# A change to a kernel

A Trainium2 kernel in Tile. Each change is traced through the code before it is run; then its result is given, and at the end why.

## The inputs

From the reference program:

~~~python
kernel_name = 'mk_flamingo_gated_d2_seqx_r2_d0c4ad'
~~~

The reference program's inputs, by name, type and shape:

~~~text
x: float32 [4, 1024, 1024]
ctx_2048: float32 [4, 1024, 1024]
g_xattn: float32 [2]
g_ffn: float32 [2]
L0_ffn_weight: float32 [1024, 1024]
L0_ffn_norm_weight: float32 [1024]
L1_ffn_router_w: float32 [1024, 8]
L1_ffn_Wa: float32 [8, 1024, 128]
L1_ffn_Wb: float32 [8, 128, 1024]
~~~

## The kernel

This version passes the check below. Parts that the changes do not touch are left out, as marked.

~~~python
import math
from contextlib import ExitStack
import concourse.bass as bass
import concourse.tile as tile
from concourse import bass_isa, mybir
from concourse.ap import dram_disjoint_views
from concourse.masks import make_identity, make_upper_triangular
from concourse._compat import with_exitstack
F32 = mybir.dt.float32
BF16 = mybir.dt.bfloat16
I32 = mybir.dt.int32
U32 = mybir.dt.uint32
# ... lines 13 to 16 left out
PSUM = bass.MemoryType.PSUM
DRAM = bass.MemoryType.DRAM
P = 128
D = 1024
NB = D // P
HALF = 512
NE = 8
TOP_K = 2
NC = 2 * NE
ORDERED = {
    mybir.EngineType.PE, mybir.EngineType.DVE, mybir.EngineType.Activation, mybir.EngineType.Pool,
}
W_COL, K_COL, B_COL, XW = D, D + 2, D + 3, D + 4
# ... lines 30 to 38 left out
MAGIC = 1.5 * 2.0**23
# ... lines 40 to 42 left out
def flamingo_kernel(
# ... lines 44 to 48 left out
    g_xattn: bass.AP,
    g_ffn: bass.AP,
    w_t: bass.AP,
    gamma: bass.AP,
    w_router: bass.AP,
    wa: bass.AP,
    wb: bass.AP,
    out: bass.AP,
):
    nc = tc.nc
    B, S, _ = x.shape
    NT = B * S // P
    TPB = S // P
# ... lines 62 to 64 left out
    const = ctx.enter_context(tc.tile_pool(name="const", bufs=1))
    small = ctx.enter_context(tc.tile_pool(name="small", bufs=4))
    dram = ctx.enter_context(tc.tile_pool(name="dram", bufs=1, space=DRAM))
    ident = const.tile([P, P], F32, name="ident")
    make_identity(nc, ident)
# ... lines 70 to 76 left out
    nc.gpsimd.memset(neg_magic, -MAGIC)
# ... lines 78 to 84 left out
    nc.sync.dma_start(gamma_sb, gamma.partition_broadcast(P))
    mean_all = const.tile([P, NT], F32, name="mean_all")
    a_all = const.tile([P, NT], F32, name="a_all")
    amax_all = const.tile([P, NT], F32, name="amax_all")
    w0T = const.tile([P, NB, D], BF16, name="w0T")
    w_scale = const.tile([P, 1], F32, name="w_scale")
    NTOK = NT * P
    LIST = NTOK // P
# ... lines 93 to 98 stand in the diff
    x1_dram = [dram.tile([P, D], F32, name=f"x1_{t}", tag=f"x1_{t}") for t in range(NT)]
    def power(dst, src, exponent):
        nc.gpsimd.tensor_tensor(dst, src, exponent, ALU.pow)
    def mean_var(src, name):
        st = small.tile([P, 2, 6], F32, tag="st", name=f"st_{name}")
        for j in range(2):
            nc.vector.bn_stats(st[:, j, :], src[:, j * HALF : (j + 1) * HALF])
        mv = small.tile([P, 2], F32, tag="mv", name=f"mv_{name}")
        nc.vector.bn_aggr(mv, st.rearrange("p a b -> p (a b)"))
        return mv
    def rsqrt_var(mv, name):
        ve = small.tile([P, 1], F32, tag="ve", name=f"ve_{name}")
        nc.vector.tensor_scalar(ve, mv[:, 1:2], LN_EPS, None, ALU.add)
# ... lines 112 to 114 left out
    def normalize(dst, src, mv, rstd, name, scale=1.0):
        if scale != 1.0:
            k = small.tile([P, 1], F32, tag="lnk", name=f"lnk_{name}")
            nc.vector.tensor_scalar(k, rstd, scale, None, ALU.mult)
        else:
            k = rstd
        nb = small.tile([P, 1], F32, tag="lnb", name=f"lnb_{name}")
        nc.vector.tensor_scalar(nb, mv[:, 0:1], k, -1.0, ALU.mult, ALU.mult)
        nc.scalar.activation(dst, src, AF.Identity, bias=nb, scale=k)
    def cols(k):
        return slice(k * P, (k + 1) * P)
    with ExitStack() as s1:
        w1 = s1.enter_context(tc.tile_pool(name="w1", bufs=2))
        wqp = s1.enter_context(tc.tile_pool(name="wqp", bufs=4))
        ps_t = s1.enter_context(tc.tile_pool(name="ps_t", bufs=2, space=PSUM))
        ps_m = s1.enter_context(tc.tile_pool(name="ps_m", bufs=3, space=PSUM))
# ... lines 131 to 133 left out
        NH = HALF // P
# ... lines 135 to 137 left out
        def total(src, name, mean=None, func=AF.Copy):
            tot = small.tile([P, 1], F32, tag=f"tot{func == AF.Copy}", name=f"tot_{name}")
            if mean is None:
                nc.scalar.activation(junk(), src, func, accum_out=tot)
# ... lines 142 to 144 left out
        class Fp8:
            def scales(self, amax, eps):
# ... lines 147 to 149 left out
                self.up = small.tile([P, NB], F32, tag=f"up{name[0]}", name=f"up_{name}")
# ... lines 151 to 154 left out
                self.down = small.tile([P, NB], F32, tag=f"down{name[0]}", name=f"down_{name}")
# ... lines 156 to 178 left out
        class Media(Fp8):
            def __init__(self, t):
                self.t, self.name = t, f"w{t}"
# ... lines 182 to 184 left out
            def range(self):
                rmax = small.tile([P, NB], F32, tag="rmaxw", name=f"rmax_{self.name}")
                nc.vector.tensor_reduce(
                    rmax, self.c.rearrange("p (b k) -> p b k", k=P), AX.X, ALU.max,
                    apply_absolute_value=True,
                )
                self.amax = small.tile([P, NB], F32, tag="bmax", name=f"bmax_{self.name}")
                nc.gpsimd.partition_all_reduce(self.amax, rmax, P, RED.max)
# ... lines 193 to 195 left out
            def quantize(self):
                self.scales(self.amax, W_EPS)
                self.round(self.c, self.size)
                b, hf, j = self.t // TPB, self.t % TPB // NH, self.t % NH
                if j == 0:
                    wqs[b, hf] = wqp.tile([P, NB, HALF], F32, tag="wq", name=f"wq_{b}_{hf}")
# ... lines 202 to 209 left out
        class Rows(Fp8):
            def __init__(self, t):
                self.t, self.name = t, f"x{t}"
# ... lines 213 to 227 left out
            def normalize(self):
                t = self.t
                nb = small.tile([P, 1], F32, tag="nba", name=f"nb_a{t}")
                nc.vector.tensor_scalar(nb, self.mu, self.rstd, -1.0, ALU.mult, ALU.mult)
                self.h = w1.tile([P, D], F32, tag="h", name=f"h_{t}")
                nc.scalar.activation(self.h, self.x, AF.Identity, bias=nb, scale=self.rstd)
                self.size = w1.tile([P, D], BF16, tag="sizex", name=f"size_{self.name}")
                nc.scalar.activation(self.size, self.x, AF.Abs, bias=nb, scale=self.rstd)
            def range(self):
                self.amax = small.tile([P, NB], F32, tag="amaxx", name=f"amax_{self.name}")
                nc.vector.tensor_reduce(
                    self.amax, self.h.rearrange("p (b k) -> p b k", k=P), AX.X, ALU.max,
                    apply_absolute_value=True,
                )
# ... lines 242 to 247 left out
            def transpose(self):
                self.pt = []
                for g in range(2):
                    pt = ps_t.tile([P, 4, P], F32, tag="pt", name=f"ptx_{self.t}_{g}")
                    for j in range(4):
                        nc.tensor.transpose(pt[:, j, :], self.hd[:, 4 * g + j, :], ident)
                    self.pt.append(pt)
            def take(self):
                self.hT = w1.tile([P, NB, P], F32, tag="hT", name=f"hT_{self.t}")
                for g in range(2):
                    nc.scalar.copy(self.hT[:, 4 * g : 4 * g + 4, :], self.pt[g])
# ... lines 259 to 325 left out
        rows = [Rows(t) for t in range(NT)]
# ... lines 327 to 329 left out
        def step(t):
            near, new, ahead, past = (at(rows, t + i) for i in (1, 2, 3, -1))
# ... lines 332 to 372 left out
            last = t - (NT - TPB)
# ... lines 374 to 389 left out
        with tc.manual_schedule(engines=ORDERED):
# ... lines 391 to 406 left out
            for t in range(1, TPB):
# ... lines 408 to 414 left out
                if t == 2:
                    stats(rows[1])
                elif t == 3:
                    rows[2].load()
                    rows[3].load()
                elif t == 5:
                    rows[1].range()
                    rows[1].quantize()
                    stats(rows[2])
            for t in range(NT):
                step(t)
            rows[NT - 1].residual()
            rows[NT - 1].spread()
            rows[NT - 1].factor()
            rows[NT - 1].extreme()
# ... lines 430 to 437 left out
    aq_all = const.tile([P, NT], F32, name="aq_all")
# ... lines 439 to 442 left out
    before = const.tile([P, P], BF16, name="before")
    make_upper_triangular(nc, before, 1.0, diag=False)
    ones16 = const.tile([P, P], BF16, name="ones16")
    nc.gpsimd.memset(ones16, 1.0)
    unit_i = const.tile([P, NU], I32, name="unit_i")
    nc.gpsimd.iota(unit_i, pattern=[[1, NU]], base=0, channel_multiplier=0)
    unit_f = const.tile([P, NU], F32, name="unit_f")
    nc.vector.tensor_copy(unit_f, unit_i)
    class_f = unit_f[:, 0:NC]
    token = const.tile([P, NT], I32, name="token")
    nc.gpsimd.iota(token, pattern=[[P, NT]], base=0, channel_multiplier=1)
    seen = const.tile([P, NC], BF16, name="seen")
    nc.gpsimd.memset(seen, 0.0)
# ... lines 456 to 468 stand in the diff
    )
    nc.sync.dma_start(list_dram[NROW : NROW + 1, :], nowhere[0:1, 0:P])
    zero = w2.tile([P, XW], F32, tag="u", name="zero", bufs=1)
# ... lines 472 to 478 stand in the diff
        nc.sync.dma_start(xs[t][:, 0:D], x1_dram[t])
    def load_keys(t):
        kvs[t] = w2.tile([P, D], F32, tag="kv", name=f"kv_{t}")
        nc.sync.dma_start(kvs[t], mr[t])
    def load_values(t):
        vTs[t] = w2.tile([P, NB, P], F32, tag="vT", name=f"vT_{t}")
        nc.sync.dma_start(vTs[t].rearrange("p k j -> p (k j)"), vr[t])
    def load_router():
        nc.sync.dma_start(wr_sb, w_router.rearrange("(k p) e -> p k e", p=P))
    def load_expert(e):
        nc.sync.dma_start(wa_sb[:, e, :, :], wa[e].rearrange("(k p) r -> p k r", p=P))
    def halves(hf):
        return slice(hf * HALF, (hf + 1) * HALF)
    class BitLinear:
        def __init__(self, t):
            self.t, self.x = t, xs[t][:, 0:D]
        def scale(self):
            t = self.t
            self.u = w2.tile([P, D], F32, tag="u", name=f"u2_{t}", bufs=1)
            nc.vector.scalar_tensor_tensor(
                self.u, self.x, mean_all[:, t : t + 1], gamma_sb, ALU.subtract, ALU.mult
# ... lines 500 to 505 left out
        def quantize(self):
            nc.vector.tensor_scalar(self.u, self.u, QN, MAGIC, ALU.max, ALU.add)
            self.q = w2.tile([P, D], BF16, tag="q16", name=f"q16_{self.t}", bufs=1)
            nc.scalar.activation(self.q, self.u, AF.Identity, bias=neg_magic)
        def transpose(self):
            self.pt = ps_t.tile([P, NB, P], BF16, tag="pt", name=f"ptq_{self.t}")
            for k in range(NB):
                nc.tensor.transpose(self.pt[:, k, :], self.q[:, k * P : (k + 1) * P], ident16)
            self.qT = w2.tile([P, NB, P], BF16, tag="qT16", name=f"qT16_{self.t}", bufs=1)
            nc.scalar.copy(self.qT, self.pt)
        def product(self, hf):
            cols = halves(hf)
            po = ps_a.tile([P, HALF], F32, tag="acc", name=f"f0_{self.t}_{hf}")
            for k in range(NB):
                nc.tensor.matmul(
                    po, self.qT[:, k, :], w0T[:, k, cols],
                    start=(k == 0), stop=(k == NB - 1),
                )
            self.po = po
        def add(self, hf):
            cols = halves(hf)
            nc.vector.scalar_tensor_tensor(
                self.x[:, cols], self.po, f0_scale, self.x[:, cols], ALU.mult, ALU.add
            )
        def moments(self):
            self.mv = mean_var(self.x, f"c{self.t}")
            self.rstd = rsqrt_var(self.mv, f"c{self.t}")
# ... lines 533 to 538 left out
        def queries(self):
            t = self.t
            qs[t] = w2.tile([P, D], F32, tag="q", name=f"q_{t}")
            nc.scalar.activation(qs[t], self.x, AF.Identity, bias=self.nb, scale=self.k)
    class Softmax:
        def __init__(self, t, mb):
            self.t, self.mb, self.name = t, mb, f"{t}_{mb}"
        def scores(self):
            t, mb, kv = self.t, self.mb, kvs[self.t]
            sc = ps_s.tile([P, D], F32, tag="sc", name=f"sc_{self.name}")
            for nh in range(2):
                nc.tensor.matmul(
                    sc[:, halves(nh)], qs[t][:, mb * P : (mb + 1) * P], kv[:, halves(nh)],
# ... lines 552 to 554 left out
            nc.vector.tensor_reduce(nmax, sc, AX.X, ALU.max, negate=True)
            self.rden = small.tile([P, 1], F32, tag="rden", name=f"rden_{self.name}")
            self.e = w2.tile([P, D], F32, tag="e", name=f"e_{self.name}", bufs=3)
            self.den = small.tile([P, 1], F32, tag="den", name=f"den_{self.name}")
            nc.scalar.activation(self.e, sc, AF.Exp, bias=nmax, accum_out=self.den)
        def total(self):
            nc.vector.reciprocal(self.rden, self.den)
        def weights(self):
            nc.scalar.activation(self.e, self.e, AF.Copy, scale=self.rden)
# ... lines 564 to 576 stand in the diff
                            eT[32 * q : 32 * q + 32, i, :, :],
                            sq[32 * i : 32 * i + 32, q, :, :, :].rearrange(
                                "a k j b -> a k (j b)"
                            ),
                        )
                eTs[t, hf] = eT
    sqs, eTs, avs = {}, {}, {}
    def attend(t, hf, piece):
        if piece == 0:
            avs[t] = ps_v.tile([P, HALF], F32, tag="av", name=f"av_{t}_{hf}")
        eT, po = eTs[t, hf], avs[t]
        for k in (2 * piece, 2 * piece + 1):
            nc.tensor.matmul(
                po.rearrange("p (j i b) -> p j i b", j=4, i=4),
                vTs[t][:, k, :],
                eT[:, :, k, :].rearrange("p i (j b) -> p j i b", j=4),
                start=(k == 0), stop=(k == NB - 1),
            )
    def attended(t, hf):
        cols, x = halves(hf), xs[t]
        nc.vector.scalar_tensor_tensor(
            x[:, cols], avs[t], tg_x1, x[:, cols], ALU.mult, ALU.add
        )
    class Route:
        def __init__(self, t):
            self.t, self.x = t, xs[t]
        def moments(self):
            t = self.t
            self.mv = mean_var(self.x, f"d{t}")
            ve = small.tile([P, 1], F32, tag="ve", name=f"ve_d{t}")
            nc.vector.tensor_scalar(ve, self.mv[:, 1:2], LN_EPS, None, ALU.add)
            self.rstd = self.x[:, K_COL : K_COL + 1]
            power(self.rstd, ve, neg_half)
            self.nrm = small.tile([P, 1], F32, tag="nrm", name=f"nrm_{t}")
            nc.gpsimd.tensor_scalar(
                self.nrm, self.mv[:, 1:2], self.rstd, self.rstd, ALU.mult, ALU.mult
            )
            power(self.nrm, self.nrm, half_c)
            nc.gpsimd.tensor_scalar(
                self.nrm, self.nrm, math.sqrt(D), NORM_EPS, ALU.mult, ALU.max
            )
        def normalize(self):
            t = self.t
            nb = self.x[:, B_COL : B_COL + 1]
            nc.vector.tensor_scalar(nb, self.mv[:, 0:1], self.rstd, -1.0, ALU.mult, ALU.mult)
            self.h = w2.tile([P, D], F32, tag="h", name=f"hm_{t}", bufs=1)
            nc.scalar.activation(
                self.h, self.x[:, 0:D], AF.Identity, bias=nb, scale=self.rstd
            )
        def transpose(self, g):
            if g == 0:
                self.hT = w2.tile([P, NB, P], F32, tag="mT", name=f"hmT_{self.t}", bufs=1)
            self.pt = ps_t.tile([P, 4, P], F32, tag="pt", name=f"pt_hmT_{self.t}_{g}")
            for j in range(4):
                k = 4 * g + j
                nc.tensor.transpose(
                    self.pt[:, j, :], self.h[:, k * P : (k + 1) * P], ident
                )
        def take(self, g):
            nc.scalar.copy(self.hT[:, 4 * g : 4 * g + 4, :], self.pt)
        def logits(self):
            self.pr = ps_a.tile([P, NE], F32, tag="acc", name=f"pr_{self.t}")
            for k in range(NB):
                nc.tensor.matmul(
                    self.pr, self.hT[:, k, :], wr_sb[:, k, :],
                    start=(k == 0), stop=(k == NB - 1),
                )
        def softmax(self):
            t = self.t
            nc.vector.reciprocal(self.nrm, self.nrm)
            lg = small.tile([P, NE], F32, tag="lg", name=f"lg_{t}")
            nc.vector.tensor_scalar(lg, self.pr, self.nrm, None, ALU.mult)
            lmax = small.tile([P, 1], F32, tag="lmax", name=f"lmax_{t}")
            nc.vector.tensor_reduce(lmax, lg, AX.X, ALU.max, negate=True)
            self.pe = small.tile([P, NE], F32, tag="pe", name=f"pe_{t}")
            self.den = small.tile([P, 1], F32, tag="rsum", name=f"rsum_{t}")
            nc.scalar.activation(self.pe, lg, AF.Exp, bias=lmax, accum_out=self.den)
        def choose(self):
# ... lines 655 to 659 left out
            idx = small.tile([P, 8], U32, tag="idx", name=f"idx_{t}")
            nc.vector.max_index(idx, top, pe)
            idf = small.tile([P, TOP_K], F32, tag="idf", name=f"idf_{t}")
            nc.vector.tensor_copy(idf, idx[:, 0:TOP_K])
            wsum = small.tile([P, 1], F32, tag="wsum", name=f"wsum_{t}")
            nc.vector.tensor_tensor(wsum, top[:, 0:1], top[:, 1:2], ALU.add)
# ... lines 666 to 668 left out
            nc.vector.tensor_scalar(rw[:, 2:3], top[:, 0:1], wsum, tg_f1, ALU.mult, ALU.mult)
            i0, i1 = idf[:, 0:1], idf[:, 1:2]
            rise = small.tile([P, 2], F32, tag="rise", name=f"rise_{t}")
            nc.gpsimd.tensor_scalar(rise[:, 0:1], i0, i1, None, ALU.is_lt)
            nc.gpsimd.tensor_scalar(rise[:, 1:2], i0, i1, None, ALU.is_gt)
            kept = small.tile([P, 2], F32, tag="kept", name=f"kept_{t}")
            nc.gpsimd.tensor_scalar(kept, rw[:, 0:2], rise[:, 0:1], None, ALU.mult)
# ... lines 676 to 682 stand in the diff
            nc.gpsimd.tensor_scalar(self.cls[:, 1:2], i0, i1, float(NE), ALU.max, ALU.add)
        def classify(self):
            self.oh = small.tile([P, NC], BF16, tag="oh", name=f"oh_{self.t}")
            for i in range(TOP_K):
                part = slice(i * NE, (i + 1) * NE)
                nc.vector.tensor_scalar(
                    self.oh[:, part], class_f[:, part], self.cls[:, i : i + 1], None,
                    ALU.is_equal,
                )
        def count(self):
            self.pk = ps_t.tile([P, NC], F32, tag="pt", name=f"pk_{self.t}")
            nc.tensor.matmul(self.pk, ones16, seen, start=True, stop=False)
            nc.tensor.matmul(self.pk, before, self.oh, start=False, stop=True)
        def enlist(self):
            t = self.t
            ahead = small.tile([P, NC], F32, tag="ahead", name=f"ahead_{t}")
            nc.vector.tensor_tensor(ahead, self.pk, self.oh, ALU.mult)
            nc.vector.tensor_tensor(seen, seen, self.oh, ALU.add)
            rank = small.tile([P, TOP_K], F32, tag="rank", name=f"rank_{t}")
            nc.vector.tensor_reduce(
                rank, ahead.rearrange("p (i e) -> p i e", i=TOP_K), AX.X, ALU.add
            )
            self.slot = small.tile([P, TOP_K], I32, tag="slot", name=f"slot_{t}")
            nc.vector.scalar_tensor_tensor(
                self.slot, self.cls, float(NTOK), rank, ALU.mult, ALU.add
            )
        def send(self):
# ... lines 710 to 716 stand in the diff
                )
    def step(t, mb, before):
        now = Softmax(t, mb) if 0 <= t < NT else None
        lin, lin2 = lins.get(t + 1), lins.get(t + 2)
        done = t - 1 if 0 < t <= NT else None
        route, listed = routes.get(t - 2), routes.get(t - 3)
        if route and mb == 3:
            route.transpose(0)
            route.take(0)
        if now:
            now.scores()
        if before:
            before.turn()
        if now:
            now.total()
            now.weights()
        if mb == 0:
            if listed:
                listed.count()
            if route:
                attended(t - 2, 1)
                route.moments()
        elif mb == 1:
            if lin:
                lin.product(1)
            if route:
                route.normalize()
            if listed:
                listed.enlist()
            if lin2:
                lin2.scale()
        elif mb == 2:
            if listed:
                listed.send()
            if lin:
                lin.add(1)
            if lin2:
                lin2.clip()
        elif mb == 3:
            if route:
                route.transpose(1)
                route.take(1)
            if lin:
                lin.moments()
        elif mb == 4:
            if done is not None:
                attended(done, 0)
            if lin2:
                lin2.quantize()
        elif mb == 5:
# ... lines 767 to 769 left out
            if route:
                route.softmax()
        elif mb == 6:
            if route:
                route.choose()
        elif mb == 7:
            if route:
                route.classify()
            if lin2:
                lin2.add(0)
        if done is not None:
            attend(done, mb // 4, mb % 4)
            if mb == 7:
                routes[done] = Route(done)
        if mb == 4 and route:
            route.logits()
        elif mb == 5 and lin2:
            lin2.transpose()
        elif mb == 6 and lin2:
            lin2.product(0)
        if mb == 0 and 0 <= t < NT:
            load_values(t)
        if mb == 2 and t + 3 < NT:
            load_rows(t + 3)
            lins[t + 3] = BitLinear(t + 3)
        if mb == 3 and 0 <= t + 1 < NT:
            load_keys(t + 1)
        if mb == 4 and t == 0:
            load_router()
# ... lines 799 to 942 stand in the diff
                )
# ... lines 944 to 987 stand in the diff
]
_OUTS = [((4, 1024, 1024), "float32")]
def kernel(**inputs):
    import numpy as _np
    import concourse.bacc as _bacc
    import concourse.tile as _tile
    from concourse import mybir as _mybir
# ... lines 995 to 1001 left out
    for name in _INS:
        a = _np.ascontiguousarray(inputs[name])
        arrays[f"in_{name}_dram"] = a
        args.append(
            nc.dram_tensor(
                f"in_{name}_dram", a.shape, _mybir.dt.from_np(a.dtype), kind="ExternalInput"
            ).ap()
        )
    for i, (shape, dtype) in enumerate(_OUTS):
        dt = _mybir.dt.from_np(_np.dtype(dtype))
        args.append(nc.dram_tensor(f"out_{i}_dram", shape, dt, kind="ExternalOutput").ap())
# ... lines 1013 to 1016 left out
~~~

## The check

Each version is built for the chip and then run in the instruction-level simulator with its race detector on. The run must end, and the outputs must be finite and agree with the reference within bounds. A version can fail by a data race, a semaphore race, a deadlock, NaN or inf, wrong values, a read of memory that it has not written, or a refusal by the build. The simulator fills memory that was never written with NaN and refuses most reads of bytes that still belong to an earlier tile. Tile gives a tile its slot at its first write; tiles of one tag take their slots in the order in which the code first writes them, while other ready work may be reordered; a deadlock over slots is found when the kernel is built.

## Change 1, to the kernel above

~~~diff
--- before.py
+++ after.py
@@ -93,6 +93,9 @@
     NROW = NC * LIST
     NS = (NTOK + (NE - 1) * (P - 1)) // P
     NU = 2 * NS
+    LATE = 3
+    EARLY = 12
+    assert EARLY <= ((NT - LATE) * P - (NE - 1) * (P - 1)) // P
     x3_dram = dram.tile([NTOK + 1, XW], F32, name="x3")
     x4_dram = dram.tile([NTOK + 1, D], F32, name="x4")
     list_dram = dram.tile([NROW + 1, P], I32, name="lists")
@@ -456,13 +459,15 @@
     wts = ctx.enter_context(tc.tile_pool(name="wts", bufs=1))
     wa_sb = wts.tile([P, NE, NB, P], F32, name="wa_sb")
     wr_sb = wts.tile([P, NB, NE], F32, name="wr_sb")
-    s2 = ExitStack()
-    w2 = s2.enter_context(tc.tile_pool(name="w2", bufs=2))
-    ps_s = s2.enter_context(tc.tile_pool(name="ps_s", bufs=2, space=PSUM))
-    ps_t = s2.enter_context(tc.tile_pool(name="ps_t2", bufs=1, space=PSUM))
-    ps_v = s2.enter_context(tc.tile_pool(name="ps_v", bufs=2, space=PSUM))
-    ps_a = s2.enter_context(tc.tile_pool(name="ps_a", bufs=1, space=PSUM))
-    nowhere = w2.tile([P, NROW], I32, tag="sq", name="nowhere")
+    eT_wb = wts.tile([P, 2, NE // 2 * D], F32, name="eT_wb")
+    eT_all = eT_wb.rearrange("p h (i k j) -> p h i k j", i=4, k=NB)
+    wb_sb = eT_wb.rearrange("p h (e d) -> p (h e) d", d=D)
+    w2 = ctx.enter_context(tc.tile_pool(name="w2", bufs=2))
+    ps_s = ctx.enter_context(tc.tile_pool(name="ps_s", bufs=2, space=PSUM))
+    ps_t = ctx.enter_context(tc.tile_pool(name="ps_t2", bufs=1, space=PSUM))
+    ps_v = ctx.enter_context(tc.tile_pool(name="ps_v", bufs=2, space=PSUM))
+    ps_a = ctx.enter_context(tc.tile_pool(name="ps_a", bufs=1, space=PSUM))
+    nowhere = w2.tile([P, NROW], I32, tag="kv", name="nowhere")
     nc.gpsimd.memset(nowhere, NTOK)
     nc.sync.dma_start(
         list_dram[0:NROW, :].rearrange("(p a) b -> p (a b)", p=P), nowhere
@@ -472,7 +477,10 @@
     nc.gpsimd.memset(zero, 0.0)
     nc.sync.dma_start(x3_dram[NTOK : NTOK + 1, :], zero[0:1, :])
     nc.sync.dma_start(x4_dram[NTOK : NTOK + 1, :], zero[0:1, 0:D])
-    lists = dram_disjoint_views(list_dram, TOP_K)
+    lists = dram_disjoint_views(list_dram, 2 * TOP_K)
+    x3_parts = dram_disjoint_views(x3_dram, 2)
+    def late(t):
+        return int(t >= NT - LATE)
     xs, kvs, qs, vTs = {}, {}, {}, {}
     def load_rows(t):
         xs[t] = w2.tile([P, XW], F32, tag="x", name=f"y_{t}", bufs=6)
@@ -564,13 +572,16 @@
         def turn(self):
             t, hf, j = self.t, self.mb // 4, self.mb % 4
             if j == 0:
-                sqs[t] = w2.tile([P, 4, NB, 4, 32], F32, tag="sq", name=f"sq_{t}_{hf}")
+                sq = w2.tile([P, 4, XW], F32, tag="sq", name=f"sq_{t}_{hf}")
+                sqs[t] = sq.rearrange("p i m -> p (i m)")[:, 0 : 4 * D].rearrange(
+                    "p (q k j b) -> p q k j b", q=4, k=NB, j=4
+                )
             sq = sqs[t]
             nc.vector.transpose(
                 sq[:, :, :, j, :], self.e.rearrange("p (k q a) -> p q k a", k=NB, q=4)
             )
             if j == 3:
-                eT = w2.tile([P, 4, NB, P], F32, tag="eT", name=f"eT_{t}_{hf}")
+                eT = eT_all[:, hf]
                 for i in range(4):
                     for q in range(4):
                         nc.sync.dma_start(
@@ -676,7 +687,7 @@
             moved = small.tile([P, 2], F32, tag="moved", name=f"moved_{t}")
             nc.gpsimd.tensor_scalar(moved, rw[:, 1:3], rise[:, 1:2], None, ALU.mult)
             nc.gpsimd.tensor_tensor(self.x[:, W_COL : W_COL + 2], kept, moved, ALU.add)
-            nc.sync.dma_start(x3_dram[t * P : (t + 1) * P, :], self.x)
+            nc.sync.dma_start(x3_parts[late(t)][t * P : (t + 1) * P, :], self.x)
             self.cls = small.tile([P, TOP_K], F32, tag="cls", name=f"cls_{t}")
             low = self.cls[:, 0:1]
             nc.gpsimd.tensor_scalar(low, i0, i1, None, ALU.min)
@@ -710,7 +721,7 @@
             t = self.t
             for i in range(TOP_K):
                 nc.gpsimd.indirect_dma_start(
-                    lists[i].rearrange("r c -> (r c)").unsqueeze(1),
+                    lists[2 * late(t) + i].rearrange("r c -> (r c)").unsqueeze(1),
                     bass.IndirectOffsetOnAxis(ap=self.slot[:, i : i + 1], axis=0),
                     token[:, t : t + 1],
                     None,
@@ -799,144 +810,184 @@
         elif mb == 4 and 0 < t <= NE:
             load_expert(t - 1)
         return now
-    lins, now, routes = {}, None, {}
-    load_rows(0)
-    lins[0] = BitLinear(0)
-    with tc.manual_schedule(engines=ORDERED):
-        for t in range(-2, NT + 3):
-            for mb in range(NB):
-                now = step(t, mb, now)
-    s2.close()
-    plan = ctx.enter_context(tc.tile_pool(name="plan", bufs=1))
-    wb_sb = plan.tile([P, NE, D], F32, name="wb_sb")
-    for e in range(NE):
-        nc.sync.dma_start(wb_sb[:, e, :], wb[e])
-    idx = plan.tile([P, NU], I32, name="idx")
-    experts = plan.tile([1, NU], I32, name="experts")
-    with ExitStack() as s3:
-        p3 = s3.enter_context(tc.tile_pool(name="p3", bufs=1))
-        ps_p = s3.enter_context(tc.tile_pool(name="ps_p", bufs=1, space=PSUM))
-        def column(name, n=1, dtype=F32, rows=NC):
-            return p3.tile([rows, n], dtype, name=name)
-        upto = column("upto", NC, BF16)
-        make_upper_triangular(nc, upto, 1.0, diag=True)
-        nc.gpsimd.memset(upto[0:NE, NE:NC], 0.0)
-        row_i = column("row_i", dtype=I32, rows=NU)
-        nc.gpsimd.iota(row_i, pattern=[[1, 1]], base=0, channel_multiplier=1)
-        row_f = column("row_f", rows=NU)
-        nc.vector.tensor_copy(row_f, row_i)
-        kind_i, expert_i = column("kind_i", dtype=I32), column("expert_i", dtype=I32)
-        nc.vector.tensor_scalar(kind_i, row_i[0:NC, :], 3, None, ALU.arith_shift_right)
-        nc.vector.tensor_scalar(expert_i, row_i[0:NC, :], NE - 1, None, ALU.bitwise_and)
-        kind = column("kind")
-        nc.vector.tensor_copy(kind, kind_i)
-        vals = column("vals", 3)
-        nc.vector.tensor_copy(vals[:, 1:2], expert_i)
-        nc.vector.memset(vals[:, 2:3], 1.0)
-        count = ps_p.tile([NC, 1], F32, name="count")
-        nc.tensor.matmul(count, seen, ones16[:, 0:1], start=True, stop=True)
-        units = column("units")
-        nc.vector.tensor_scalar(
-            units, count, 1.0 / P, (P - 1) / (2.0 * P), ALU.mult, ALU.add
-        )
-        nc.vector.tensor_scalar(units, units, MAGIC, MAGIC, ALU.add, ALU.subtract)
-        units16 = column("units16", dtype=BF16)
-        nc.vector.tensor_copy(units16, units)
-        ends_ps = ps_p.tile([NC, 1], F32, name="ends_ps")
-        nc.tensor.matmul(ends_ps, upto, units16, start=True, stop=True)
-        ends = column("ends")
-        nc.vector.scalar_tensor_tensor(ends, kind, float(NS), ends_ps, ALU.mult, ALU.add)
-        starts = column("starts")
-        nc.vector.tensor_tensor(starts, ends, units, ALU.subtract)
-        nc.vector.tensor_scalar(
-            vals[:, 0:1], row_f[0:NC, :], float(LIST), starts, ALU.mult, ALU.subtract
-        )
-        of = column("of", NU)
-        nc.vector.tensor_scalar(of, unit_f[0:NC, :], starts, None, ALU.is_ge)
-        nc.vector.scalar_tensor_tensor(
-            of, unit_f[0:NC, :], ends, of, ALU.is_lt, ALU.mult
-        )
-        er = ps_p.tile([1, NU], F32, name="er")
-        nc.tensor.matmul(er, vals[:, 1:2], of, start=True, stop=True)
-        nc.vector.tensor_copy(experts, er)
-        got = ps_p.tile([NU, 3], F32, name="got")
-        nc.tensor.matmul(got, of, vals, start=True, stop=True)
-        rest = column("rest", rows=NU)
-        nc.vector.tensor_scalar(rest, row_f, float(NROW), None, ALU.subtract)
-        base = column("base", rows=NU)
-        nc.vector.tensor_copy(base, got[:, 0:1])
-        rows_f = column("rows_f", rows=NU)
-        nc.vector.scalar_tensor_tensor(rows_f, got[:, 2:3], rest, base, ALU.mult, ALU.add)
-        rows = column("rows", dtype=I32, rows=NU)
-        nc.vector.tensor_scalar(rows, rows_f, float(NROW), None, ALU.add)
-        lists_i = column("lists_i", P, I32, rows=NU)
-        nc.gpsimd.indirect_dma_start(
-            lists_i, None, list_dram[:, :], bass.IndirectOffsetOnAxis(ap=rows[:, :1], axis=0)
-        )
-        lists_f = column("lists_f", P, rows=NU)
-        nc.vector.tensor_copy(lists_f, lists_i)
-        pl = ps_p.tile([P, NU], F32, name="pl")
-        nc.tensor.transpose(pl, lists_f, ident[0:NU, 0:NU])
-        nc.vector.tensor_copy(idx, pl)
-    w3 = ctx.enter_context(tc.tile_pool(name="w3", bufs=2))
-    ps_d = ctx.enter_context(tc.tile_pool(name="ps_d", bufs=2, space=PSUM))
-    ps_t3 = ctx.enter_context(tc.tile_pool(name="ps_t3", bufs=2, space=PSUM))
-    ps_u = ctx.enter_context(tc.tile_pool(name="ps_u", bufs=2, space=PSUM))
+    plans = ctx.enter_context(tc.tile_pool(name="plans", bufs=1))
+    upto = plans.tile([NC, NC], BF16, name="upto")
+    make_upper_triangular(nc, upto, 1.0, diag=True)
+    nc.gpsimd.memset(upto[0:NE, NE:NC], 0.0)
+    row_i = plans.tile([P, 1], I32, name="row_i")
+    nc.gpsimd.iota(row_i, pattern=[[1, 1]], base=0, channel_multiplier=1)
+    row_f = plans.tile([P, 1], F32, name="row_f")
+    nc.vector.tensor_copy(row_f, row_i)
+    kind = plans.tile([NC, 1], F32, name="kind")
+    nc.vector.tensor_scalar(kind, row_f[0:NC, :], float(NE), None, ALU.is_ge)
+    ecol = plans.tile([NC, 1], F32, name="ecol")
+    nc.vector.scalar_tensor_tensor(
+        ecol, kind, -float(NE), row_f[0:NC, :], ALU.mult, ALU.add
+    )
+    expert = plans.tile([NC, P], F32, name="expert")
+    nc.gpsimd.memset(expert, 0.0)
+    nc.vector.tensor_scalar(expert, expert, ecol, None, ALU.add)
+    class Plan:
+        def __init__(self, name, n, classes, earlier=None):
+            self.name, self.n, self.nc, self.earlier = name, n, classes, earlier
+            self.idx = self.tile("idx", P, n, I32)
+            self.experts = self.tile("experts", 1, n, I32)
+        def tile(self, name, rows, cols=1, dtype=F32):
+            return plans.tile([rows, cols], dtype, name=f"{name}_{self.name}")
+        def measure(self):
+            n, e = self.nc, self.earlier
+            count = ps_a.tile([n, 1], F32, tag="acc", name=f"count_{self.name}")
+            nc.tensor.matmul(count, seen[:, 0:n], ones16[:, 0:1], start=True, stop=True)
+            half = (P - 1) / (2.0 * P)
+            u = self.tile("units", n)
+            nc.vector.tensor_scalar(u, count, 1.0 / P, half if e else -half, ALU.mult, ALU.add)
+            nc.vector.tensor_scalar(u, u, MAGIC, MAGIC, ALU.add, ALU.subtract)
+            if e:
+                nc.vector.tensor_tensor(u[0 : e.nc, :], u[0 : e.nc, :], e.taken, ALU.subtract)
+            self.units = u
+            self.units16 = self.tile("units16", n, dtype=BF16)
+            nc.vector.tensor_copy(self.units16, u)
+        def place(self):
+            n, e = self.nc, self.earlier
+            ends_ps = ps_a.tile([n, 1], F32, tag="acc", name=f"ends_ps_{self.name}")
+            nc.tensor.matmul(ends_ps, upto[0:n, 0:n], self.units16, start=True, stop=True)
+            ends, starts = self.tile("ends", n), self.tile("starts", n)
+            nc.vector.scalar_tensor_tensor(
+                ends, kind[0:n, :], float(NS - EARLY), ends_ps, ALU.mult, ALU.add
+            )
+            nc.vector.tensor_tensor(starts, ends, self.units, ALU.subtract)
+            self.vals = self.tile("vals", n, 2)
+            nc.vector.memset(self.vals[:, 1:2], 1.0)
+            nc.vector.tensor_scalar(
+                self.vals[:, 0:1], row_f[0:n, :], float(LIST), starts, ALU.mult, ALU.subtract
+            )
+            if e:
+                nc.vector.tensor_tensor(
+                    self.vals[0 : e.nc, 0:1], self.vals[0 : e.nc, 0:1], e.taken, ALU.add
+                )
+            self.of = self.tile("of", n, self.n)
+            nc.vector.tensor_scalar(self.of, unit_f[0:n, 0 : self.n], starts, None, ALU.is_ge)
+            nc.vector.scalar_tensor_tensor(
+                self.of, unit_f[0:n, 0 : self.n], ends, self.of, ALU.is_lt, ALU.mult
+            )
+            if not e:
+                first = self.tile("first", n)
+                nc.vector.tensor_scalar(first, starts, float(self.n), None, ALU.min)
+                self.taken = self.tile("taken", n)
+                nc.vector.tensor_scalar(
+                    self.taken, ends, float(self.n), first, ALU.min, ALU.subtract
+                )
+        def find(self):
+            n, m = self.nc, self.n
+            er = ps_a.tile([P, m], F32, tag="acc", name=f"er_{self.name}")
+            nc.tensor.matmul(er, expert[0:n, :], self.of, start=True, stop=True)
+            nc.vector.tensor_copy(self.experts, er[0:1, :])
+            if not self.earlier:
+                self.wrow = self.tile("wrow", P, m, I32)
+                nc.vector.tensor_scalar(self.wrow, er, float(P), row_f, ALU.mult, ALU.add)
+            got = ps_a.tile([m, 2], F32, tag="acc", name=f"got_{self.name}")
+            nc.tensor.matmul(got, self.of, self.vals, start=True, stop=True)
+            rest, base = self.tile("rest", m), self.tile("base", m)
+            nc.vector.tensor_scalar(rest, row_f[0:m, :], float(NROW), None, ALU.subtract)
+            nc.vector.tensor_copy(base, got[:, 0:1])
+            rows_f = self.tile("rows_f", m)
+            nc.vector.scalar_tensor_tensor(rows_f, got[:, 1:2], rest, base, ALU.mult, ALU.add)
+            rows = self.tile("rows", m, dtype=I32)
+            nc.vector.tensor_scalar(rows, rows_f, float(NROW), None, ALU.add)
+            self.lists = self.tile("lists_i", m, P, I32)
+            src = list_dram if self.earlier else lists[0]
+            nc.gpsimd.indirect_dma_start(
+                self.lists, None, src[:, :], bass.IndirectOffsetOnAxis(ap=rows[:, :1], axis=0)
+            )
+        def list(self):
+            m = self.n
+            lists_f = self.tile("lists_f", m, P)
+            nc.vector.tensor_copy(lists_f, self.lists)
+            pl = ps_t.tile([P, m], F32, tag="pt", name=f"pl_{self.name}")
+            nc.tensor.transpose(pl, lists_f, ident[0:m, 0:m])
+            nc.vector.tensor_copy(self.idx, pl)
+    early = Plan("early", EARLY, NE)
+    rest = Plan("rest", NU - EARLY, NC, early)
     out_rows = out.rearrange("b s d -> (b s) d")
+    wb_rows = wb.rearrange("e r d -> (e r) d")
     sums = dram_disjoint_views(x4_dram, NS) + dram_disjoint_views(out_rows, NS)
+    arena = {}
     class Unit:
         def __init__(self, s):
             self.s, self.i = s, s // NS
+            self.plan, self.j = (early, s) if s < EARLY else (rest, s - EARLY)
         def spots(self):
-            return bass.IndirectOffsetOnAxis(ap=idx[:, self.s : self.s + 1], axis=0)
+            return bass.IndirectOffsetOnAxis(ap=self.plan.idx[:, self.j : self.j + 1], axis=0)
         def gather(self):
-            self.x = w3.tile([P, XW], F32, tag="xg", name=f"xg_{self.s}", bufs=12)
-            nc.gpsimd.indirect_dma_start(self.x, None, x3_dram[:, :], self.spots())
+            j = self.j % 10
+            if self.plan is early or j < 6:
+                self.x = w2.tile([P, XW], F32, tag="x", name=f"xg_{self.s}", bufs=6)
+            else:
+                self.x = arena["x"][:, j - 6, :]
+            src = x3_parts[0] if self.plan is early else x3_dram
+            nc.gpsimd.indirect_dma_start(self.x, None, src[:, :], self.spots())
             self.to = self.x[:, 0:D]
         def resume(self):
             if self.i:
-                self.to = w3.tile([P, D], F32, tag="to", name=f"to_{self.s}", bufs=3)
+                tag = ("vT", "vT", "mT")[self.s % 3]
+                bufs = 1 if tag == "mT" else 2
+                self.to = w2.tile([P, D], F32, tag=tag, name=f"to_{self.s}", bufs=bufs)
                 nc.gpsimd.indirect_dma_start(self.to, None, x4_dram[:, :], self.spots())
         def normalize(self):
-            self.h = w3.tile([P, D], F32, tag="hg", name=f"hg_{self.s}", bufs=3)
+            self.h = w2.tile([P, D], F32, tag="kv", name=f"hg_{self.s}")
             nc.scalar.activation(
                 self.h, self.x[:, 0:D], AF.Identity,
                 bias=self.x[:, B_COL : B_COL + 1], scale=self.x[:, K_COL : K_COL + 1],
             )
         def transpose(self):
             s = self.s
-            self.hT = w3.tile([P, NB, P], F32, tag="hgT", name=f"hgT_{s}")
-            for g in range(2):
-                pt = ps_t3.tile([P, 4, P], F32, tag="pt", name=f"pt_hg_{s}_{g}")
+            self.hT = w2.tile([P, NB, P], F32, tag="q", name=f"hgT_{s}")
+            if self.plan is early:
+                pt = ps_s.tile([P, NB, P], F32, tag="sc", name=f"pt_hg_{s}")
+                pts = [pt[:, 0:4, :], pt[:, 4:8, :]]
+            else:
+                pts = [
+                    pool.tile([P, 4, P], F32, tag=tag, name=f"pt_hg_{s}_{tag}")
+                    for pool, tag in ((ps_t, "pt"), (ps_a, "acc"))
+                ]
+            for g, pt in enumerate(pts):
                 for j in range(4):
                     k = 4 * g + j
                     nc.tensor.transpose(pt[:, j, :], self.h[:, k * P : (k + 1) * P], ident)
                 nc.scalar.copy(self.hT[:, 4 * g : 4 * g + 4, :], pt)
         def choose(self):
-            s = self.s
-            self.e = nc.vector.value_load(experts[0:1, s : s + 1], min_val=0, max_val=NE - 1)
-            self.wa = w3.tile([P, NB, P], F32, tag="wag", name=f"wag_{s}")
+            j = self.j
+            self.e = nc.vector.value_load(
+                self.plan.experts[0:1, j : j + 1], min_val=0, max_val=NE - 1
+            )
+            self.wa = arena["w"][:, self.s % 2, 0:D].rearrange("p (k r) -> p k r", k=NB)
             nc.vector.tensor_copy(
-                self.wa.rearrange("p k r -> p (k r)"),
+                arena["w"][:, self.s % 2, 0:D],
                 wa_sb[:, bass.ds(self.e, 1), :, :].rearrange("p o k r -> p (o k r)"),
             )
+            self.wb = arena["w"][:, 2 + self.s % 2, 0:D]
         def fetch(self):
-            self.wb = w3.tile([P, D], F32, tag="wbg", name=f"wbg_{self.s}")
-            nc.vector.tensor_copy(
-                self.wb, wb_sb[:, bass.ds(self.e, 1), :].rearrange("p o d -> p (o d)")
-            )
+            if self.plan is early:
+                nc.gpsimd.indirect_dma_start(
+                    self.wb, None, wb_rows,
+                    bass.IndirectOffsetOnAxis(ap=early.wrow[:, self.j : self.j + 1], axis=0),
+                )
+            else:
+                nc.vector.tensor_copy(
+                    self.wb, wb_sb[:, bass.ds(self.e, 1), :].rearrange("p o d -> p (o d)")
+                )
         def down(self):
             s = self.s
-            po = ps_d.tile([P, P], F32, tag="dn", name=f"dn_{s}")
+            po = ps_v.tile([P, P], F32, tag="av", name=f"dn_{s}")
             for k in range(NB):
                 nc.tensor.matmul(
                     po, self.wa[:, k, :], self.hT[:, k, :],
                     start=(k == 0), stop=(k == NB - 1),
                 )
-            self.yT = w3.tile([P, P], F32, tag="ygT", name=f"ygT_{s}")
+            self.yT = w2.tile([P, P], F32, tag="yT", name=f"ygT_{s}")
             nc.scalar.copy(self.yT, po)
         def up(self):
-            po = ps_u.tile([P, D], F32, tag="up", name=f"up_{self.s}")
+            po = ps_s.tile([P, D], F32, tag="sc", name=f"up_{self.s}")
             for hf in range(2):
                 nc.tensor.matmul(
                     po[:, halves(hf)], self.yT, self.wb[:, halves(hf)], start=True, stop=True
@@ -944,44 +995,129 @@
             self.po = po
         def finish(self):
             s, i = self.s, self.i
-            o = w3.tile([P, D], F32, tag="og", name=f"og_{s}", bufs=3)
+            o = w2.tile([P, D], F32, tag="e", name=f"og_{s}", bufs=3)
             nc.vector.scalar_tensor_tensor(
                 o, self.po, self.x[:, W_COL + i : W_COL + i + 1], self.to, ALU.mult, ALU.add
             )
             nc.gpsimd.indirect_dma_start(
-                sums[s], self.spots(), o, None,
-                bounds_check=NTOK - 1, oob_is_err=False,
+                sums[s], self.spots(), o, None, bounds_check=NTOK - 1, oob_is_err=False,
             )
     us = [Unit(s) for s in range(NU)]
-    AHEAD = 10
+    def nothing():
+        pass
+    def tail(before):
+        t = NT - 1
+        last = routes[t - 1]
+        before.turn()
+        arena["w"] = w2.tile([P, 4, XW], F32, tag="sq", name="arena_w")
+        attended(t - 1, 1)
+        last.moments()
+        attend(t, 0, 0)
+        attend(t, 0, 1)
+        last.normalize()
+        us[2].gather()
+        attend(t, 0, 2)
+        last.transpose(0)
+        last.take(0)
+        attend(t, 0, 3)
+        last.transpose(1)
+        last.take(1)
+        attended(t, 0)
+        arena["x"] = w2.tile([P, 4, XW], F32, tag="sq", name="arena_x")
+        attend(t, 1, 0)
+        last.logits()
+        us[0].normalize()
+        us[1].normalize()
+        attend(t, 1, 1)
+        last.softmax()
+        us[0].choose()
+        us[1].choose()
+        us[0].fetch()
+        attend(t, 1, 2)
+        last.choose()
+        attend(t, 1, 3)
+        last.classify()
+        attended(t, 1)
+        for e in range(NE):
+            nc.sync.dma_start(wb_sb[:, e, :], wb[e])
+        routes[t] = Route(t)
+        routes[t].moments()
+        us[0].transpose()
+        last.count()
+        last.enlist()
+        last.send()
+        us[1].transpose()
+        us[0].down()
+        routes[t].normalize()
+        us[2].normalize()
+    def hooks(s):
+        h = [nothing] * 4
+        r = routes[NT - 1]
+        if s == 0:
+            h[3] = lambda: (r.transpose(0), r.take(0))
+        elif s == 1:
+            h[1] = lambda: (r.transpose(1), r.take(1))
+            h[3] = r.logits
+        elif s == 2:
+            h[0] = r.softmax
+            h[1] = r.choose
+            h[3] = r.classify
+        elif s == 3:
+            h[1] = lambda: (r.count(), r.enlist(), r.send())
+            h[2] = rest.measure
+        elif s == 4:
+            h[1] = rest.place
+            h[3] = rest.find
+        elif s == 6:
+            h[1] = rest.list
+        return h
+    lins, now, routes = {}, None, {}
+    load_rows(0)
+    lins[0] = BitLinear(0)
     with tc.manual_schedule(engines=ORDERED):
-        for u in us[0:AHEAD]:
-            u.gather()
-        for u in us[0:3]:
-            u.normalize()
-        for u in us[0:2]:
-            u.choose()
-            u.transpose()
-        us[0].down()
-        us[0].fetch()
+        for t in range(-2, NT):
+            for mb in range(NB):
+                if t == NT - 1 and mb == 4:
+                    early.find()
+                now = step(t, mb, now)
+                if t == NT - 1:
+                    if mb == 2:
+                        early.measure()
+                    elif mb == 3:
+                        early.place()
+                    elif mb == 6:
+                        early.list()
+                        us[0].gather()
+                        us[1].gather()
+        tail(now)
+        done = 3
         for s, u in enumerate(us):
-            if s + AHEAD < NU:
-                us[s + AHEAD].gather()
+            begin, first, second, end = hooks(s)
+            begin()
+            ahead = s + 4 if s < EARLY else min(s + 9, done + 2)
+            for a in us[done : ahead]:
+                a.gather()
+            done = max(done, min(ahead, NU))
+            if s + 1 < NU and us[s + 1].plan is early:
+                us[s + 1].fetch()
             if s + 1 < NU and s != NS - 1:
                 us[s + 1].resume()
             if s == NS:
                 u.resume()
             if s + 1 < NU:
                 us[s + 1].down()
+            first()
             if s + 2 < NU:
                 us[s + 2].choose()
                 us[s + 2].transpose()
+            second()
             if s + 3 < NU:
                 us[s + 3].normalize()
-            if s + 1 < NU:
+            if s + 1 < NU and us[s + 1].plan is rest:
                 us[s + 1].fetch()
             u.up()
             u.finish()
+            end()
 _INS = [
     "x", "ctx_2048", "ctx_2048_t", "g_xattn", "g_ffn", "L0_ffn_weight_t", "L0_ffn_norm_weight",
     "L1_ffn_router_w", "L1_ffn_Wa", "L1_ffn_Wb",
~~~

### Trace

1. The diff, hunk by hunk:
   - The constants hunk adds `LATE`, `EARLY` and an assert.
   - The pools hunk adds `eT_wb`, viewed as `eT_all` and `wb_sb`. It keeps `w2` and four PSUM pools open to the end and moves `nowhere` to tag `kv`.
   - The views hunk makes four `lists` views and two `x3_parts`, plus `late(t)`.
   - `turn` uses an `[P, 4, XW]` `sq` and writes `eT_all[:, hf]`.
   - `choose` writes `x3_parts[late(t)]`, and `send` writes `lists[2 * late(t) + i]`.
   - The plan becomes class `Plan`, with `early` and `rest`. `Unit` reuses tags `x`, `kv`, `q`, `e`, `vT`, `mT`, `av`, `sc`, `pt`, `acc` and `sq`.
   - The last hunk ends the step loop at `NT` instead of `NT + 3`, and adds `tail`, `hooks` and a new unit loop.

2. Numbers. B·S = 4096, so NT = 32, TPB = 8, NTOK = 4096, LIST = 32, NROW = 512, NS = 4985 // 128 = 38 and NU = 76. The assert compares 12 with (29·128 − 889) // 128 = 22, so it holds. `rest` has 64 slots, and class-1 units start at s = 38, hence j = 26 = NS − EARLY, matching `kind * (NS - EARLY)`.

3. Does the early count see exactly tiles 0..28? `early.measure()` follows step(31, 2). There `listed = routes.get(t - 3)` is 28; it was enlisted at mb 1 and sent at mb 2. `late(28)` is 0, so that send went to `lists[0]` and `lists[1]`. Early units are floored: count/128 − 127/256, rounded, gives k for 128k and for 128k + 127. Every early row is therefore full of tokens from tiles below 29, and the `x3_parts[0]` gather touches no byte that tiles 29 to 31 write. The early side is consistent.

4. Is the arithmetic of `rest` sound? It takes ceil(count/128) minus `taken`, ends offset by 26 for class 1, and list row `class*32 - starts + taken + j`. This continues each class where `early` stopped. `er` is [P, m] with the expert id on every partition, so `wrow = 128*e + p` addresses `wb_rows`. VectorE reads one PSUM input in each of these instructions; in `rows_f`, `rest` and `base` are in SBUF. GpSimd touches no PSUM in `Plan`. These operands are legal.

5. PSUM: `sc` is 2 × 4 KiB = four banks, `pt` one, `av` two and `acc` one, which makes eight, the full 16 KiB the Trainium skill's PSUM page gives. For the one `acc` slot, `count` at mb 2, `ends_ps` at mb 3 and `er`, `got` before step(31, 4) are each read by VectorE before `pr` opens at mb 4. In the unit loop, `pr` of tile 31 opens at s = 1 `end` and is read at s = 2 `begin`, ahead of `rest.measure` at s = 3. For `pt`, `pk` of tile 28 is read at mb 1, and `pl` comes at mb 6. No later read is left behind a slot's next owner.

6. Can `eT_all` be overwritten while still needed? Half 0 of tile t is written by the `turn` in step(t, 4), and `attend(t-1, 0, ..)` ended in step(t, 3). Half 1 is written in step(t+1, 0), after `attend(t-1, 1, ..)` ended in step(t, 7). `wb_sb` overlays the same tile, and its loads follow `attend(31, 1, 3)` and `attended(31, 1)` in the code, so the tracked WAR edge orders them.

7. Could the `x` slots deadlock? At s = 2 `us[5].gather()` precedes `r.choose()`, which still writes `y_31` on the ordered Pool queue. Six slots exist. By then xg_0 and xg_1 have had their last reads, in `finish` at s = 0 and s = 1, earlier in program order. Slots come from a free pool, so xg_5 does not need the slot of y_31. At s = 13, us[17] (j = 5) finds us[12] finished. Arena rows recur ten units apart: us[28] is gathered at s = 20, after us[18] finished. This closes, given free-pool allocation.

8. Arena weights: `choose` for us[s+2] rewrites row s % 2 in trip s, and us[s].down read that row in trip s−1. `fetch` for us[s+1] rewrites a `wb` row last read by us[s−1].up in trip s−1. us[0] fetches in `tail`, and us[12], the first of `rest`, fetches at s = 11 after the early fetches. Each row is written before its read.

9. The removed trips. The old loop ran t to 34, so the trips t = 32, 33 and 34 must be reproduced by hand. What did they do?
   - t = 32: `route` = 30; `listed` = routes[29] does `count` at mb 0, `enlist` at mb 1 and `send` at mb 2; attention of tile 31 runs.
   - t = 33: `route` = 31, `listed` = 30.
   - t = 34: `listed` = 31.

   Against that, `last = routes[t - 1]` in `tail` is routes[30]. It gets moments, normalize, transpose, logits, softmax, choose, classify, count, enlist and send. `r = routes[NT - 1]` in `hooks` is routes[31], and it gets the same chain, with `h[1] = lambda: (r.count(), r.enlist(), r.send())` at s = 3.

10. Who lists tile 29? Step(31, ·) has `route` = 29: moments at mb 0, `choose` at mb 6 (writing its x3 rows through `x3_parts[1]`), `classify` at mb 7. Its listing belonged to t = 32. The callers of `count`, `enlist` and `send` are `listed` in `step` (28 at t = 31), `last` (30) and `r` (31). The hidden lines 767 to 769 sit in the mb 5 branch of `step`, before tile 29 is classified at t = 31, so they cannot list it. No printed call puts tile 29 into `lists` or `seen`.

11. Following it through: tokens 29·128 = 3712 to 3839 never enter a list. Ranks stay contiguous because `seen` omits them too, so counts and lists agree and nothing reads an unwritten list row (unused entries hold NTOK). Units then scatter only listed tokens: class 0 to `x4_dram`, class 1 to `out_rows`. Output rows 3712 to 3839 have no other printed writer, since `out` is used only through `sums`. Those 128 rows keep their unwritten fill, which is NaN. `resume` gathers only rows of listed tokens, written by class-0 units, or the zeroed row NTOK, so the run itself need not trap on a read.

12. Ranking: the slot question in step 7 closes by free-pool allocation. The omission of tile 29's listing holds on every schedule and for all data. The forecast is that the run ends with 128 output rows unwritten, seen as NaN in the output; finite wrong values would be the alternative only if the output buffer started out zeroed.

Verdict before the run: it produces NaN or inf (chance of passing: 4 in 100).

### Result

The version produced NaN or inf.

~~~text
output 0 (4, 1024, 1024): relative error nan (under 2e-2 is asked for); farthest at (3, 640, 0): nan for -1.1188119649887085; 131072 of 4194304 elements are not finite
~~~

## Trying a fix

Steps 10 and 11 found it: tile 29 is never listed. The first bad place, (3, 640, 0), is token 3712 = 29·128, and 131072 elements are 128 rows of 1024. The repair must supply `count`, `enlist` and `send` for `routes[29]`; here they go in `tail`, before tile 30's.

~~~diff
--- before.py
+++ after.py
@@ -1008,6 +1008,7 @@
     def tail(before):
         t = NT - 1
-        last = routes[t - 1]
+        last, listed = routes[t - 1], routes[t - 2]
         before.turn()
+        listed.count()
         arena["w"] = w2.tile([P, 4, XW], F32, tag="sq", name="arena_w")
         attended(t - 1, 1)
@@ -1016,4 +1017,6 @@
         attend(t, 0, 1)
         last.normalize()
+        listed.enlist()
+        listed.send()
         us[2].gather()
         attend(t, 0, 2)
~~~

Tile 29 enters `seen` and the late views before tile 30 is counted and before `rest.measure`, so its 128 rows gain writers. The one `pt` slot goes from `pl` to `pk` of tile 29, which `enlist` reads before `last.transpose(0)` opens the next. The early plan has already read its count, and `late(29)` keeps the scatter off its views. What remains is a race or wrong finite values that the NaN hid. Chance of passing: 86 in 100.

The patched version passed the check.

The run confirms that listing tile 29 in `tail` closes the fault, with no race, deadlock or non-finite value; the patched version was not run on a chip. It cures the fault by restoring dropped work and gives up no part of the change. By the code, the three calls could also stand just before `last.count()`, where the `pt` slot is free again; no run tested that place.

## Why change 1 failed

The rule comes from the code: every tile must be counted and enlisted before `rest.measure` reads `seen`, and sent before `rest.find` gathers the lists, since only listed tokens are written to `out`. In the starting kernel the trip t = 32 protected tile 29.

By the code, a chip would also leave these rows unwritten, holding whatever the buffer held (not run).

The trace in hindsight. Steps 9 to 11 decided it, and both runs bear them out.

The runs settle step 7's free-pool doubt as far as build and simulator go: both versions reached the comparison, so no slot deadlock arose. They also bear out step 10 on the left-out lines 767 to 769, which do not list tile 29. The finite alternative in step 12 is settled by the first run, since the output held NaN. Step 11's claim that counts and lists agree fits that run too, since no other rows were non-finite. The pass of the patched version shows the arithmetic of step 4 giving right values, which the NaN had left open.

To carry over. When a software-pipelined loop is cut short and its last trips are rewritten by hand, list for every tile still in flight each stage that the removed trips ran, and find the new caller of each one.
